# A change to a kernel

A Trainium2 kernel in raw Bass. Each change is traced through the code before it is run; then its result is given, and at the end why.

## The inputs

From the reference program:

~~~python
kernel_name = 'mk_flamingo_gated_d1_seqx_r4_45ef9e'
~~~

The reference program's inputs, by name, type and shape:

~~~text
x: float32 [4, 512, 512]
ctx_1024: float32 [4, 512, 256]
g_xattn: float32 [1]
g_ffn: float32 [1]
L0_xattn_in_proj_w: float32 [512, 256]
L0_xattn_conv_w: float32 [512, 1, 4]
L0_xattn_conv_b: float32 [512]
L0_xattn_x_proj_w: float32 [48, 512]
L0_xattn_dt_proj_w: float32 [512, 16]
L0_xattn_dt_proj_b: float32 [512]
L0_xattn_A_log: float32 [512, 16]
L0_xattn_D: float32 [512]
L0_ffn_w1: float32 [2048, 512]
L0_ffn_w2: float32 [2048, 512]
L0_ffn_w3: float32 [512, 2048]
~~~

## The kernel

This version passes the check below. Parts that the changes do not touch are left out, as marked.

~~~python
from contextlib import ExitStack
import concourse.bass as bass
from concourse import mybir
from concourse.alu_op_type import AluOpType as ALU
ACT = mybir.ActivationFunctionType
AX = mybir.AxisListType
F32 = mybir.dt.float32
BF16 = mybir.dt.bfloat16
F8 = mybir.dt.float8e4
F16 = mybir.dt.float16
P = 128
NB, L, DM = 4, 512, 512
DC = 256
NS, RANK = 16, 16
NE = DM // P
KC = DC // P
FF = 2048
KF = FF // P
NCH = FF // 512
TAPS = 4
WCOLS = DM * FF // P
GN = 2
STEPS = NS // GN
PER = NE * STEPS
ALL = NB * PER
NH = 6
LEAD = 4
MAGIC = 12582912.0
MAGIC16 = 1536.0
FRONT = {1: -1, 2: 8, 3: 17}
TOTAL = 19
PAIR = {2: 25, 3: 37, 4: 49, 5: 64, 6: 87, 7: 99}
ROWS = RANK + 2 * NS
WC = 2048
NW = 3 * WCOLS // WC
SPLIT = (2, 3)
HALF = L // 2
END = 13
SLOTS = ALL - LEAD + 1
TILE = (38, 44, 50, 56, 70, 76, 82, 88, 94, 100, 106, 112, 118, 124, 130, 136)
def tile_slot(i):
    return TILE[i]
BY_VECTOR = (14, 16, 25, 45, 49, 53, 62, 67, 68, 73, 77, 84, 90, 94, 115, 122)
def c_by_vector(k):
    return k in BY_VECTOR
def split(k):
    return k // PER in SPLIT
# ... lines 48 to 51 left out
    def did(self, ins, mark=None):
        ins.then_inc(self.sem, self.step)
        self.n += self.step
        if mark is not None:
            self.at[mark] = self.n
    def now(self):
        return self.sem, self.n
    def of(self, mark):
        return self.sem, self.at[mark] if self.known else self.at.get(mark, self.step)
def build(nc, book, x, ctx_t, in_w, xp_w, dt_w, weights, consts, out):
    u_dram = nc.dram_tensor("u_scratch", [NB, P, NE, L], F32).ap()
    xd_dram = nc.dram_tensor("xd_scratch", [NB, ROWS, L], F32).ap()
    with ExitStack() as ctx:
        def sb(name, shape, dt=F32):
            return ctx.enter_context(nc.sbuf_tensor(name, shape, dt))
        def sem(name):
            return ctx.enter_context(nc.semaphore(name))
        def line(name):
            return Line(sem("s_" + name), book, name)
        def loads(name):
            return Line(sem("d_" + name), book, name, 16)
# ... lines 73 to 85 left out
        dbank = [ctx.enter_context(nc.psum_tensor(f"da{i}", [P, GN, L], F32)) for i in range(2)]
        bank_y, bank_a, bank_b, bank_t = [ctx.enter_context(nc.psum_tensor(f"bank_{n}", [P, 512], F32))
# ... lines 88 to 157 left out
        PV, PA, PG = line("prep_vector"), line("prep_scalar"), line("prep_pool")
        FV, FA, FP = line("front_vector"), line("front_scalar"), line("front_tensor")
        GV, GA, GP = line("softplus_vector"), line("softplus_scalar"), line("dt_proj_tensor")
        HA, HG = line("state_scalar"), line("state_pool")
        CV = line("vector_products")
        BV, BP = line("first_products"), line("first_rows_of_b")
        ZV, ZA, ZG, ZP = line("z_vector"), line("z_scalar"), line("z_pool"), line("z_tensor")
        WV, WA, WP = line("weight_vector"), line("weight_scalar"), line("weight_tensor")
        YV, YA = line("y_vector"), line("y_scalar")
        MV, MA, MP, MG = line("mlp_vector"), line("mlp_scalar"), line("mlp_tensor"), line("mlp_pool")
# ... lines 168 to 171 left out
        def where(k):
            return k // PER, k // STEPS % NE, k % STEPS
# ... lines 174 to 176 left out
        def quarters(of):
            return of.rearrange("p (n t) -> p n t", n=4)
        def flat(of):
            return of.rearrange("p a b -> p (a b)")
        def u_at(b, e):
            return u_s[:, e, :] if b else u2[e]
        def in_bank(b, e):
            return bank_y if b == 1 and e == 0 else conv_bank(e)
        def conv_bank(e):
            return (bank_b, bank_a)[e % 2]
# ... lines 187 to 204 left out
        def dt_bank(g):
            return (bank_a, bank_b, bank_a, bank_t)[g] if g < NE else (bank_a, bank_b)[g % 2]
# ... lines 207 to 264 left out
        def dt_scalar(act, g):
            act.wait_ge(*GP.of(("dt", g)))
            ins = act.activation(dt2[g % 4], dt_bank(g)[:, :], ACT.Softplus)
            if g:
                GA.did(ins)
                ins = act.activation(dt_bank(g)[:, :], dt_bank(g)[:, :], ACT.Softplus)
            GA.did(ins, ("dt", g))
        def du_vector(v, g):
            v.wait_ge(*GA.of(("dt", g)))
            if g >= NE:
                v.wait_ge(*d_u[g // 2 % 2].of(g // 2))
                v.wait_ge(s_m1, m1_done(STEPS * (g - 3) - 1))
            GV.did(v.tensor_tensor(du2[g % 4], dt_bank(g)[:, :] if g else dt2[0], u2[g % 4], ALU.mult), ("du", g))
# ... lines 278 to 336 left out
                FV.did(v.scalar_tensor_tensor(out=u_s[:, e, :], in0=conv_bank(e)[:, :], scalar=1.0, in1=vbuf[e % 2],
                                              op0=ALU.add, op1=ALU.mult), ("u", b, e))
        def front_tensor(pe, b, k):
            e, odd = (k - FRONT[b]) // 2, (k - FRONT[b]) % 2
            if 0 <= e < NE and not odd:
                if e == 0:
                    pe.wait_ge(*d_ctx[b % 2].of(b))
                if b == 1 and e == 1:
                    pe.wait_ge(*GV.of(("du", 2)))
                    pe.wait_ge(*BV.of(2))
                elif e >= 2:
                    pe.wait_ge(*FV.of(("u", b, e - 2)))
                elif b > 1:
                    pe.wait_ge(*FV.of(("u", b - 1, e + 2)))
                in_proj(pe, b, e, in_bank(b, e))
            if 0 <= e < NE and odd:
                conv_tensor(pe, b, e)
            if 0 <= e - 1 < NE and odd:
                x_proj(pe, b, e - 1)
        def row_statistics(v, i):
            b, t = i // NE, i % NE
            if t == 0:
                if b == 0:
                    v.wait_ge(*d_x.of(0))
                else:
                    v.wait_ge(*d_stage[(1, 2, 0)[b - 1]].of(("x", b)))
            rows = (xin[:, t, :], *(stage[n][:, t * L:(t + 1) * L] for n in (1, 2, 0)))[b]
            ZV.did(v.bn_stats(xbn[:, i % 4, :], rows), ("rows", i))
            if i:
                v.wait_ge(*ZV.of(("rows", i - 1)))
                ZV.did(v.bn_aggr(xmv[:, i - 1, :], xbn[:, (i - 1) % 4, :]))
            if i == 15:
                v.wait_ge(*ZV.of(("rows", i)))
                ZV.did(v.bn_aggr(xmv[:, i, :], xbn[:, i % 4, :]), "rows")
        def variance_scalar(act):
            act.wait_ge(*ZV.of("rows"))
            act.wait_ge(*PV.of("consts"))
            ZA.did(act.activation(rstd_h, xmv[:, :, 1], ACT.Identity, bias=eps), "var")
        def z_scales(act, b):
            n = slice(NE * b, NE * (b + 1))
            if b == 0:
                act.wait_ge(*ZG.of("rstd"))
                act.activation(rstd_h, rstd, ACT.Copy, scale=0.5)
            for i in range(NE * b, NE * (b + 1)):
                ins = act.activation(zmr[:, i:i + 1], xmv[:, i, 0:1], ACT.Copy, scale=rstd[:, i:i + 1])
            ZA.did(ins)
            act.wait_ge(*ZA.now())
            act.activation(zbias[:, n], zmr[:, n], ACT.Copy, scale=-1.0)
            ZA.did(act.activation(zbias_h[:, n], zmr[:, n], ACT.Copy, scale=-0.5), ("scales", b))
        def z_slot(i):
            return (26, 28, 30, 31, 36, 42, 48, 54, 68, 74, 80, 86, 98, 104, 110, 117)[i]
        def z_turn_slot(i):
            b, q = i // NE, i % NE
            return z_slot(i) + (1 if b == 0 else 2)
        def z_turned_by(i):
            return i - NE if i < NE * (NB - 1) else i - NE + 1
        def z_turned_in(i):
            return i + NE if i < 2 * NE else i + NE - 1 if 2 * NE < i < 3 * NE + 1 else None
        def z_parts(i):
            b, q = i // NE, i % NE
            if b not in SPLIT:
                return [(slice(0, L), i, xin[:, q, :])]
            h, p = q // 2, q % 2
            return [(slice(HALF * j, HALF * (j + 1)), NE * b + 2 * p + j,
                     xin[:, 2 * p + j, HALF * h:HALF * (h + 1)]) for j in range(2)]
        def z_at(i):
            return xr if i < NE else gbuf[:, i % NE, :]
        def z_scalar(act, i):
            b, q = i // NE, i % NE
            if i == 0:
                act.wait_ge(*GV.of(("du", NE + 1)))
            elif b == 0:
                act.wait_ge(*ZP.of(("zt", i - 1)))
            else:
                if q == 0:
                    act.wait_ge(*d_x.of(b))
                act.wait_ge(*MA.of(("xr", i - NE)))
                if i == NE:
                    act.wait_ge(*GV.of(("du", NE)))
                else:
                    act.wait_ge(*MV.of(("g", z_turned_by(i) - 1, NCH - 1)))
            act.wait_ge(*ZA.of(("scales", b)))
            for part, n, rows in z_parts(i):
                act.activation(z_at(i)[:, part], rows, ACT.Identity, bias=zbias[:, n:n + 1], scale=rstd[:, n:n + 1])
                ins = act.activation((bank_a if b else bank_b)[:, part], rows, ACT.Tanh,
                                     bias=zbias_h[:, n:n + 1], scale=rstd_h[:, n:n + 1])
            ZA.did(ins, ("z", i))
        def z_vector(v, i):
            v.wait_ge(*ZA.of(("z", i)))
            ZV.did(v.scalar_tensor_tensor(out=z_at(i), in0=(bank_a if i >= NE else bank_b)[:, :], scalar=1.0,
                                          in1=z_at(i), op0=ALU.add, op1=ALU.mult), ("zz", i))
        def z_turn_tensor(pe, i):
            b, q = i // NE, i % NE
            pe.wait_ge(*ZV.of(("zz", i)))
            if i == 0:
                pe.wait_ge(*FA.of(("xd", NB - 1)))
            elif b == 0:
                pe.wait_ge(*YV.of(("p", i - 1)))
            else:
                pe.wait_ge(*MA.of(("xqT", z_turned_by(i))))
            for c in range(NE):
                mm = pe.transpose(bank_t[:, c * P:(c + 1) * P], z_at(i)[:, c * P:(c + 1) * P], ident[:, :])
            ZP.did(mm, ("zt", i))
        def z_turn_scalar(act, i):
            act.wait_ge(*ZP.of(("zt", i)))
            if i == NE:
                act.wait_ge(*WV.of("gx"))
            ZA.did(act.activation(gbuf[:, i % NE, :], bank_t[:, :], ACT.Identity, scale=gx_h), ("gT", i))
# ... lines 445 to 458 left out
        def gate(v, g):
            b, q = g // NE, g % NE
            v.wait_ge(s_sum, STEPS * (g + 1))
            v.wait_ge(*ZA.of(("gT", g)))
            YV.did(v.tensor_tensor(bank_y[:, :], bank_y[:, :], gbuf[:, q, :], ALU.mult))
            if b in SPLIT:
                h, p = q // 2, q % 2
                if p == 0:
                    for t in (2 * h, 2 * h + 1):
                        v.wait_ge(*d_out[t].of(NE * (b - 2) + t))
                v.wait_ge(*YV.now())
                to, rows = [of[:, 2 * h:2 * h + 2, 2 * p * P:2 * (p + 1) * P].rearrange("p c (j d) -> p j c d", j=2)
                            for of in (x2[b % 2], xin)]
                YV.did(v.tensor_tensor(to, bank_y[:, :].rearrange("p (j c d) -> p j c d", j=2, c=2), rows, ALU.add),
                       ("y", g))
                return
            if g == NE:
                v.wait_ge(*WA.of(("sign", NW - 1)))
            v.wait_ge(*YV.now())
            YV.did(v.tensor_tensor(columns(x2[b % 2], q), by_rows(bank_y[:, :]), columns(xin, q), ALU.add), ("y", g))
# ... lines 479 to 576 left out
        def second_half(k):
            return k < ALL and split(k) and where_split(k)[1] == 1
        def carried(g_, k):
            b, h, q, n = where_split(k)
            if n == 0:
                g_.wait_ge(*HA.of(("gain", b)))
                g_.wait_ge(*HA.of(PER * b + 4 * q + 3))
                HG.did(g_.tensor_tensor(hl[:, q, :], hl[:, q, :], gain[:, q, :], ALU.mult), ("carried", k))
# ... lines 585 to 672 left out
        def times_c(g_, k):
            b, q, s = where(k)
            g_.wait_ge(s_scan, k + 1)
            if split(k):
                b, h, q, n = where_split(k)
                t = slice(HALF * h, HALF * (h + 1))
                if h == 0:
                    g_.wait_ge(*HA.of(k))
                    if q == 0:
                        g_.wait_ge(*d_cc[n // GN].of(b))
                        g_.wait_ge(*d_cc[n // GN + 1].of(b))
                ins = g_.tensor_tensor(quarters(flat(hh[k % NH])), quarters(flat(hh[k % NH])), cc[:, n:n + 4, t],
                                       ALU.mult)
            else:
                if q == 0:
                    g_.wait_ge(*d_cc[s].of(b))
                ins = g_.tensor_tensor(hh[k % NH][:, :, :], hh[k % NH][:, :, :], cc[:, s * GN:(s + 1) * GN, :],
                                       ALU.mult)
            ins.then_inc(s_m2, 1)
# ... lines 692 to 731 left out
        LAST = NB * NE - 1
# ... lines 733 to 774 left out
        def cfac_pool(g_, i, n):
            t = i % NE
            g_.wait_ge(*MA.of(("v1", i)))
            MG.did(g_.tensor_tensor(cfac[:, t:t + n], v1[:, t:t + n], nhalf[:, 0:n], ALU.pow), ("cfac", i))
# ... lines 779 to 792 left out
        def rows_scalar(act, i, n):
            c = slice(i % NE, i % NE + n)
            act.wait_ge(*MV.of(("amx", i + n - 1)))
            if i == 0:
                act.wait_ge(*WV.of("gx"))
            if at_end(i):
                MA.did(act.activation(sah[:, c], amx[:, c], ACT.Copy, scale=m1), ("sah", i))
                MA.did(act.activation(kk[:, c], amx[:, c], ACT.Copy, scale=m2))
            else:
                act.activation(sah[:, c], amx[:, c], ACT.Copy, scale=m1h)
                MA.did(act.activation(asq[:, c], amx[:, c], ACT.Square), ("sah", i + n - 1))
                act.wait_ge(*MA.now())
                MA.did(act.activation(kk[:, c], asq[:, c], ACT.Copy, scale=m12h))
            act.wait_ge(*MA.now())
            MA.did(act.activation(k2[:, c], kk[:, c], ACT.Square, scale=FF ** -0.5), ("k2", i + n - 1))
# ... lines 808 to 813 left out
        def xt_tensor(pe, i):
# ... lines 815 to 830 left out
            MP.did(mm, ("xT", i))
        def xqt_scalar(act, i):
            act.wait_ge(*MP.of(("xT", i)))
            MA.did(act.activation(xqT[i % 2].rearrange("p a b -> p (a b)"), half_words(bank_x(i))[:, 0:512], ACT.Identity,
                                  bias=nmagic16), ("xqT", i))
# ... lines 836 to 891 left out
        def square_scalar(act, i):
            act.wait_ge(*MV.of(("h", i, NCH - 1)))
            MA.did(act.activation(view(room, 4096, 1024).bitcast(BF16), h_all(i), ACT.Square,
                                  accum_out=ssq[:, 0:1]), ("sq", i))
            act.wait_ge(*MA.now())
            act.wait_ge(*MA.of(("k2", rows_by(i))))
            mean_square(act, i, 0, True)
# ... lines 899 to 923 left out
        def rk_scalar(act, i):
            act.wait_ge(*MG.of(("rh", i)))
            MA.did(act.activation(rk, rh, ACT.Copy, scale=kk[:, i % NE:i % NE + 1]), ("rk", i))
        def scale_vector(v, i):
            v.wait_ge(*MV.of(("peak", i)))
            v.wait_ge(*MA.of(("rk", i)))
            MV.did(v.tensor_scalar(hm, am1, rk, 1e-5, ALU.mult, ALU.max), ("hm", i))
            v.wait_ge(*MV.now())
            MV.did(v.reciprocal(hinv, hm))
            v.wait_ge(*MV.now())
            MV.did(v.tensor_scalar(csh, hinv, rk, 127.0, ALU.mult, ALU.mult), ("csh", i))
        def fin_scalar(act, i):
            act.wait_ge(*MV.of(("hm", i)))
            MA.did(act.activation(fin[i % 2], hm, ACT.Copy, scale=g3d), ("fin", i))
# ... lines 938 to 953 left out
        def hq_scalar(act, i, half):
            if half == 0:
                act.wait_ge(*MV.of(("csh", i)))
            h = h_at(i)[:, 2 * half:2 * half + 2, :].rearrange("p a b -> p (a b)")
            MA.did(act.activation(h16_at(i, half), h, ACT.Identity, bias=magic16, scale=csh), ("hq", i, half))
        def rh_pool(g_, i):
            g_.wait_ge(*MA.of(("v2", i)))
            MG.did(g_.tensor_tensor(rh, v2_at(i), nhalf[:, 0:1], ALU.pow), ("rh", i))
# ... lines 962 to 973 left out
        def ht_tensor(pe, i, r):
            if i == LAST:
                pe.wait_ge(*(MA if r < 2 else MG).of(("hq", i, r)))
                if r == 0:
                    pe.wait_ge(*turned_by(i - 1, 0).of(("hqT", i - 1, 0)))
                elif r == 1:
                    pe.wait_ge(*MA.of(("xqT", i)))
                elif r == 2:
                    pe.wait_ge(*turned_by(i - 1, 1).of(("hqT", i - 1, 1)))
                else:
                    pe.wait_ge(*MA.of(("th", i, 3)))
            else:
                pe.wait_ge(*(MG if at_end(i) or i == END - 1 and r else MA).of(("hq", i, r)))
                if i >= END:
                    pe.wait_ge(*turned_by(i - 1, r).of(("hqT", i - 1, r)))
                elif i == END - 1:
                    if r:
                        pe.wait_ge(s_scan, ALL)
                    else:
                        pe.wait_ge(*MA.of(("xqT", i + 1)))
                elif r:
                    pe.wait_ge(*MA.of(("hqT", i, 0)))
                elif i == NE - 1:
                    pe.wait_ge(*MV.of(("out", i - 1)))
                elif z_turned_in(i + 1) is not None:
                    pe.wait_ge(*ZA.of(("gT", z_turned_in(i + 1))))
                else:
                    pe.wait_ge(*MA.of(("xqT", i + 1)))
            n, rows = hq_part(i, r)
            for j in range(n):
                mm = pe.transpose(half_words(bank_h(i, r))[:, j * P:(j + 1) * P], rows[:, j * P:(j + 1) * P], ident16[:, :])
            MP.did(mm, ("hT", i, r))
# ... lines 1006 to 1011 left out
        def hqt_scalar(act, i, r):
            act.wait_ge(*MP.of(("hT", i, r)))
            if r == 0 and i:
                act.wait_ge(*MP.of(("o", i - 1)))
            to, rows = hqt_part(i, r)
            MA.did(act.activation(to, rows, ACT.Identity, bias=nmagic16), ("hqT", i, r))
# ... lines 1018 to 1045 left out
        TILES = range(NB * NE)
        TURNS = [(0, NE, PER), (NE, NE, 2 * PER), (2 * NE, 2, 2 * PER + 16), (2 * NE + 2, 2, 3 * PER),
# ... lines 1048 to 1050 left out
        with nc.Block() as block:
# ... lines 1052 to 1169 left out
                            if k == last_use(b - 1, s) - LEAD + 1:
                                load_bb(b, s)
                            if k == last_use(b - 1, s) + 1:
                                load_cc(b, s)
                        if k == PER * b + 1:
                            sp.wait_ge(*x_done(NE * b - 1))
                            d_x.did(sp.dma_start(xin[:, :, :], x_rows(b)), b)
                    for i in range(END - 1):
                        if k == turned(i) + 3:
                            store_out(i)
                for i in range(END - 1, NB * NE):
                    store_out(i)
                for t in range(NE):
                    sp.wait_ge(*d_out[t].of(NE * (NB - 1) + t))
            @block.gpsimd
            def _(g_):
                for e in range(NE):
                    g_.memset(xpad0[e][:, 0:3], 0.0)
                for i in range(2):
                    ins = g_.memset(xpad[i][:, 0:3], 0.0)
                PG.did(ins, "xpad")
                g_.memset(xdt[:, :], 1.0)
                PG.did(g_.memset(xd[:, :], 1.0), "ones_row")
                PG.did(g_.memset(ident[:, :], 0.0))
                g_.wait_ge(*PG.now())
                PG.did(g_.affine_select(out=ident[:, :], in_=ident[:, :], compare_op=ALU.not_equal, fill=1.0,
                                        base=0, pattern=[[-1, P]], channel_multiplier=1), "ident")
                PG.did(g_.memset(ones[:, :], 1.0), "ones")
                for k in range(2, LEAD):
                    times_b(g_, k)
                for k in range(0, 38):
                    for first, n, done in TURNS:
                        if k == done + 4:
                            cfac_pool(g_, first, n)
                    if k < ALL and not c_by_vector(k):
                        times_c(g_, k)
                    if k + LEAD < ALL:
                        times_b(g_, k + LEAD)
                    if k == 10:
                        g_.wait_ge(*ZA.of("var"))
                        g_.wait_ge(*PV.of("consts"))
                        ZG.did(g_.tensor_tensor(rstd, rstd_h, nhalf, ALU.pow), "rstd")
                for k in range(38, 80):
                    if k < ALL and not c_by_vector(k):
                        times_c(g_, k)
                    if second_half(k + LEAD - 1):
                        add_state(g_, k + LEAD - 1)
                    if second_half(k + LEAD):
                        carried(g_, k + LEAD)
                    for i in range(END):
                        if k == tile_slot(i) + 6:
                            rh_pool(g_, i)
                    if k + LEAD < ALL:
                        times_b(g_, k + LEAD)
                    for first, n, done in TURNS:
                        if k == done + 4:
                            cfac_pool(g_, first, n)
                for k in range(80, SLOTS):
                    for i in range(END):
                        if k == tile_slot(i) + 6:
                            rh_pool(g_, i)
                    if k < ALL and not c_by_vector(k):
                        times_c(g_, k)
                    if second_half(k + LEAD - 1):
                        add_state(g_, k + LEAD - 1)
                    if second_half(k + LEAD):
                        carried(g_, k + LEAD)
                    for first, n, done in TURNS:
                        if k == done + 4:
                            cfac_pool(g_, first, n)
                    if k + LEAD < ALL:
                        times_b(g_, k + LEAD)
                times_c(g_, 125)
                times_c(g_, 126)
                times_c(g_, 127)
                hq_pool(g_, 12, 1)
                cfac_pool(g_, 14, 1)
                cfac_pool(g_, 15, 1)
                rh_pool(g_, 13)
                hq_pool(g_, 13, 0)
                hq_pool(g_, 13, 1)
                rh_pool(g_, 14)
                hq_pool(g_, 14, 0)
                hq_pool(g_, 14, 1)
                rh_pool(g_, 15)
                hq_last(g_, MG, 15, 2)
                hq_last(g_, MG, 15, 3)
            @block.scalar
            def _(act):
                act.wait_ge(*d_const.of("all"))
                PA.did(act.activation(a_neg, a_neg, ACT.Exp), "a")
                PA.did(act.activation(gates, gates, ACT.Tanh), "gates")
                act.preload_act_table_set("silu_and_others")
                first_front_scalar(act)
                act.preload_act_table_set("softplus")
                x_dbl_scalar(act, 0)
                dt_scalar(act, 0)
                exp(act, 0)
                exp(act, 1)
                dt_scalar(act, 1)
                dt_scalar(act, 2)
                dt_scalar(act, 3)
                exp(act, 2)
                exp(act, 3)
                for k in range(0, 38):
                    if k + LEAD - 2 < ALL:
                        keep_state(act, k + LEAD - 2)
                    for i in range(NW):
                        if k == round_slot(i) and rounded_by_scalar(i):
                            weight_round_scalar(act, i)
# ... lines 1280 to 1283 left out
                    for first, n, done in TURNS:
                        if k == done + 3:
                            center_scalar(act, first, n)
                    for b in (1, 2, 3):
                        front_scalar(act, b, k)
                    if k == 9:
                        variance_scalar(act)
                    for i in range(NW):
                        if k == sign_slot(i):
                            weight_sign(act, i)
                    for b in (1, 2, 3):
                        if k == FRONT[b] + 9:
                            x_dbl_scalar(act, b)
                    for n in PAIR:
                        if k == PAIR[n]:
                            dt_scalar(act, 2 * n)
                            dt_scalar(act, 2 * n + 1)
                    for i in range(END + 1):
                        if k == tile_slot(i) - 2:
                            xr_scalar(act, i)
                    for b in range(NB):
                        if k == (13, 34, 66, 94)[b]:
                            z_scales(act, b)
                    for i in TILES:
                        if k == z_slot(i):
                            z_scalar(act, i)
                    for i in range(END + 1):
                        if k == tile_slot(i) - 1:
                            xqt_scalar(act, i)
                    for first, n, done in TURNS:
                        if k == done + 5:
                            rows_scalar(act, first, min(n, END - first))
                            if first + n > END:
                                rows_scalar(act, END, 1)
                    for i in range(0, NW, 2):
                        if k == sum_slot(i):
                            weight_sum(act, i)
                for k in range(38, 80):
                    for i in range(END):
                        c = k - tile_slot(i) - 1
                        if 0 <= c < NCH:
                            tanh_scalar(act, i, c)
                    if k + LEAD - 2 < ALL:
                        keep_state(act, k + LEAD - 2)
                    for i in range(END - 1):
                        if k == tile_slot(i) + 9:
                            hqt_scalar(act, i, 1)
                    if k + LEAD < ALL:
                        exp(act, k + LEAD)
                    for i in range(END - 1):
                        if k == tile_slot(i) + 8:
                            hqt_scalar(act, i, 0)
                    for first, n, done in TURNS:
                        if k == done + 3:
                            center_scalar(act, first, n)
                    for i in range(END + 1):
                        if k == tile_slot(i) - 2:
                            xr_scalar(act, i)
                    for n in PAIR:
                        if k == PAIR[n]:
                            dt_scalar(act, 2 * n)
                            dt_scalar(act, 2 * n + 1)
                    for i in range(END):
                        if k == tile_slot(i) + 7:
                            hq_scalar(act, i, 0)
                            hq_scalar(act, i, 1)
                            fin_scalar(act, i)
                    for i in range(END):
                        if k == tile_slot(i) + 4:
                            square_scalar(act, i)
                    for i in range(END):
                        if k == tile_slot(i) + 6:
                            rk_scalar(act, i)
                    for b in range(NB):
                        if k == (13, 34, 66, 94)[b]:
                            z_scales(act, b)
                    for i in TILES:
                        if i >= NE and k == z_turn_slot(i):
                            z_turn_scalar(act, i)
                    for i in TILES:
                        if k == z_slot(i):
                            z_scalar(act, i)
                    for i in range(END + 1):
                        if k == tile_slot(i) - 1:
                            xqt_scalar(act, i)
                    for first, n, done in TURNS:
                        if k == done + 5:
                            rows_scalar(act, first, min(n, END - first))
                            if first + n > END:
                                rows_scalar(act, END, 1)
                    for b in SPLIT:
                        if k == PAIR[2 * b + 1] + 1:
                            state_gain(act, b)
                for k in range(80, SLOTS):
                    for first, n, done in TURNS:
                        if k == done + 3:
                            center_scalar(act, first, n)
                    for i in range(END):
                        c = k - tile_slot(i) - 1
                        if 0 <= c < NCH:
                            tanh_scalar(act, i, c)
                    if c_by_vector(k + LEAD - 2):
                        keep_state(act, k + LEAD - 2)
                    if k + LEAD < ALL:
                        exp(act, k + LEAD)
                    if k + LEAD - 2 < ALL and not c_by_vector(k + LEAD - 2):
                        keep_state(act, k + LEAD - 2)
                    for i in range(END + 1):
                        if k == tile_slot(i) - 2:
                            xr_scalar(act, i)
                    for n in PAIR:
                        if k == PAIR[n]:
                            dt_scalar(act, 2 * n)
                            dt_scalar(act, 2 * n + 1)
                    for i in range(END):
                        if k == tile_slot(i) + 7:
                            hq_scalar(act, i, 0)
                            hq_scalar(act, i, 1)
                            fin_scalar(act, i)
                    for i in range(END - 1):
                        if k == tile_slot(i) + 9:
                            hqt_scalar(act, i, 1)
                    for i in range(END - 1):
                        if k == tile_slot(i) + 8:
                            hqt_scalar(act, i, 0)
                    for first, n, done in TURNS:
                        if k == done + 5:
                            rows_scalar(act, first, min(n, END - first))
                            if first + n > END:
                                rows_scalar(act, END, 1)
                    for i in range(END):
                        if k == tile_slot(i) + 4:
                            square_scalar(act, i)
                    for i in range(END):
                        if k == tile_slot(i) + 6:
                            rk_scalar(act, i)
                    for i in TILES:
                        if k == z_slot(i):
                            z_scalar(act, i)
                    for i in range(END + 1):
                        if k == tile_slot(i) - 1:
                            xqt_scalar(act, i)
                    for i in TILES:
                        if i >= NE and k == z_turn_slot(i):
                            z_turn_scalar(act, i)
                    for b in range(NB):
                        if k == (13, 34, 66, 94)[b]:
                            z_scales(act, b)
                    for b in SPLIT:
                        if k == PAIR[2 * b + 1] + 1:
                            state_gain(act, b)
                act.preload_act_table_set("silu_and_others")
                tanh_scalar(act, 13, 0)
                hq_scalar(act, 12, 0)
                fin_scalar(act, 12)
                tanh_scalar(act, 13, 1)
                hqt_scalar(act, 12, 0)
                tanh_scalar(act, 13, 2)
                center_scalar(act, 14, 1)
                center_scalar(act, 15, 1)
                rows_scalar(act, 14, 1)
                xr_scalar(act, 14)
                tanh_scalar(act, 13, 3)
                xqt_scalar(act, 14)
                square_end(act, 13, 1)
                square_end(act, 13, 2)
                square_end(act, 13, 3)
                tanh_scalar(act, 14, 0)
                tanh_scalar(act, 14, 1)
                hqt_scalar(act, 13, 0)
                xr_scalar(act, 15)
                rows_scalar(act, 15, 1)
                tanh_scalar(act, 14, 2)
                xqt_scalar(act, 15)
                hqt_scalar(act, 13, 1)
                tanh_scalar(act, 14, 3)
                square_end(act, 14, 1)
                square_end(act, 14, 2)
                square_end(act, 14, 3)
                tanh_scalar(act, 15, 0)
                tanh_scalar(act, 15, 1)
                tanh_scalar(act, 15, 2)
                square_end(act, 15, 1)
                hqt_scalar(act, 14, 0)
                tanh_scalar(act, 15, 3)
                square_end(act, 15, 2)
                square_end(act, 15, 3)
                hq_last(act, MA, 15, 0)
                hq_last(act, MA, 15, 1)
                hqt_scalar(act, 15, 0)
                hqt_scalar(act, 15, 1)
            @block.tensor
            def _(pe):
# ... lines 1477 to 1481 left out
                        pe.wait_ge(*d_w[1].of("all"))
                    if e >= 2:
                        pe.wait_ge(*FA.of(("ev", 0, e - 2)))
                    in_proj(pe, 0, e, (bank_a, bank_b)[e % 2])
                pe.wait_ge(*d_in.of("all"))
                for e in range(NE):
                    if e == 0:
                        front_tensor(pe, 1, FRONT[1])
                    if e == 2:
                        warm(pe, 1, bank_b)
                    x_proj(pe, 0, e)
                dt_proj(pe, 0)
                for n in range(2 * GN):
                    spread_tensor(pe, n)
                for g in range(1, NE):
                    dt_proj(pe, g)
                for k in range(0, 38):
                    for i in range(END + 1):
                        if k == tile_slot(i) - 1:
                            xt_tensor(pe, i)
                    if 0 <= k - 1 < ALL:
                        sums(pe, k - 1)
                    for n in PAIR:
                        if k == PAIR[n]:
                            dt_proj(pe, 2 * n)
                            dt_proj(pe, 2 * n + 1)
                    for b in (1, 2, 3):
                        front_tensor(pe, b, k)
                    if k == TOTAL:
                        pe.wait_ge(*PG.of("ones"))
                        weight_total(pe)
                    for i in TILES:
                        if k == z_turn_slot(i):
                            z_turn_tensor(pe, i)
                for k in range(38, 80):
                    if 0 <= k - 1 < ALL:
                        sums(pe, k - 1)
                    for i in range(END + 1):
                        if k == tile_slot(i) - 1:
                            xt_tensor(pe, i)
                    for i in range(END - 1):
                        if k == tile_slot(i) + 9:
                            ht_tensor(pe, i, 1)
                    for i in range(END - 1):
                        if k == tile_slot(i) + 10:
                            out_tensor(pe, i, (0, 1))
                    for i in TILES:
                        if k == z_turn_slot(i):
                            z_turn_tensor(pe, i)
                    for i in range(END - 1):
                        if k == tile_slot(i) + 8:
                            ht_tensor(pe, i, 0)
                    for n in PAIR:
                        if k == PAIR[n]:
                            dt_proj(pe, 2 * n)
                            dt_proj(pe, 2 * n + 1)
                    for i in range(END + 1):
                        c = k - tile_slot(i)
                        if 0 <= c < NCH:
                            a_tensor(pe, i, c)
                    for i in range(END - 1):
                        if k == tile_slot(i) + 10:
                            out_tensor(pe, i, (2, 3))
                    for i in range(END + 1):
                        c = k - tile_slot(i)
                        if 0 <= c < NCH:
                            b_tensor(pe, i, c)
                for k in range(80, SLOTS):
                    if 0 <= k - 1 < ALL:
                        sums(pe, k - 1)
                    for n in PAIR:
                        if k == PAIR[n]:
                            dt_proj(pe, 2 * n)
                            dt_proj(pe, 2 * n + 1)
                    for i in range(END - 1):
                        if k == tile_slot(i) + 9:
                            ht_tensor(pe, i, 1)
                    for i in range(END - 1):
                        if k == tile_slot(i) + 8:
                            ht_tensor(pe, i, 0)
                    for i in range(END - 1):
                        if k == tile_slot(i) + 10:
                            out_tensor(pe, i, (0, 1))
                    for i in range(END + 1):
                        if k == tile_slot(i) - 1:
                            xt_tensor(pe, i)
                    for i in TILES:
                        if k == z_turn_slot(i):
                            z_turn_tensor(pe, i)
                    for i in range(END + 1):
                        c = k - tile_slot(i)
                        if 0 <= c < NCH:
                            a_tensor(pe, i, c)
                    for i in range(END - 1):
                        if k == tile_slot(i) + 10:
                            out_tensor(pe, i, (2, 3))
                    for i in range(END + 1):
                        c = k - tile_slot(i)
                        if 0 <= c < NCH:
                            b_tensor(pe, i, c)
                sums(pe, 125)
                sums(pe, 124)
                ab_tensor(pe, 13, 1)
                sums(pe, 126)
                sums(pe, 127)
                ht_tensor(pe, 12, 0)
                ab_tensor(pe, 13, 2)
                ab_tensor(pe, 13, 3)
                ht_tensor(pe, 12, 1)
                out_tensor(pe, 12, (0, 1))
                xt_tensor(pe, 14)
                out_tensor(pe, 12, (2, 3))
                ab_tensor(pe, 14, 0)
                ab_tensor(pe, 14, 1)
                ht_tensor(pe, 13, 0)
                ab_tensor(pe, 14, 2)
                xt_tensor(pe, 15)
                ht_tensor(pe, 13, 1)
                ab_tensor(pe, 14, 3)
                ab_tensor(pe, 15, 0)
                ab_tensor(pe, 15, 1)
                out_tensor(pe, 13)
                ab_tensor(pe, 15, 2)
                ht_tensor(pe, 14, 0)
                ab_tensor(pe, 15, 3)
                ht_tensor(pe, 14, 1)
                out_tensor(pe, 14)
                ht_tensor(pe, 15, 2)
                ht_tensor(pe, 15, 0)
# ... lines 1611 to 1614 left out
            def _(v):
# ... lines 1616 to 1647 left out
                for e in (2, 3):
                    for j in range(TAPS):
                        PV.did(v.tensor_scalar(diag_w[:, e, j, :], ident[:, :], cw[:, e, j:j + 1], None, ALU.mult),
                               "diag_w")
                du_vector(v, 0)
                for k in range(2):
                    first_products(v, GN * k)
                    first_products(v, GN * k + 1)
                    scan(v, k)
                for g in range(1, NE):
                    du_vector(v, g)
                scan(v, 2)
                for k in range(0, 38):
                    if k + LEAD - 1 < ALL:
                        scan(v, k + LEAD - 1)
                    if k + LEAD - 1 < ALL and c_by_vector(k + LEAD - 1):
                        times_c_vector(v, k + LEAD - 1)
                    for i in range(16):
                        if k == 1 + i // 3:
                            row_statistics(v, i)
                    for b in (1, 2, 3):
                        front_vector(v, b, k)
                    for first, n, done in TURNS:
                        if k == done + 2:
                            for i in range(first, first + n):
                                stats_vector(v, i)
                            for i in range(first, first + n):
                                aggr_vector(v, i)
                    for i in range(NW):
                        if k == round_slot(i) and not rounded_by_scalar(i):
                            weight_round(v, i, k + LEAD)
                    for i in range(NE):
                        if k == z_turn_slot(i):
                            y_first(v, i)
                    for i in TILES:
                        if k == z_slot(i):
                            z_vector(v, i)
                    for first, n, done in TURNS:
                        if k == done + 3:
                            rows_vector(v, first, n)
                    if k == TOTAL:
                        weight_mean(v)
                    for i in range(1, NW, 2):
                        if k == sum_slot(i):
                            weight_sum_vector(v, i)
                    for n in PAIR:
                        if k == PAIR[n]:
                            du_vector(v, 2 * n)
                            du_vector(v, 2 * n + 1)
                for k in range(38, 80):
                    for i in range(END):
                        if k == tile_slot(i) + 7:
                            scale_vector(v, i)
                    for i in range(END):
                        c = k - tile_slot(i) - 1
                        if 0 <= c < NCH:
                            gated_vector(v, i, c)
                    if k % STEPS == 0 and PER < k <= ALL:
                        gate(v, k // STEPS - 1)
                    if k + LEAD - 1 < ALL:
                        scan(v, k + LEAD - 1)
                    if k + LEAD - 1 < ALL and c_by_vector(k + LEAD - 1):
                        times_c_vector(v, k + LEAD - 1)
                    for first, n, done in TURNS:
                        if k == done + 3:
                            rows_vector(v, first, n)
                    for first, n, done in TURNS:
                        if k == done + 2:
                            for i in range(first, first + n):
                                stats_vector(v, i)
                            for i in range(first, first + n):
                                aggr_vector(v, i)
                    for i in range(END):
                        if k == tile_slot(i) + 4:
                            peak_vector(v, i)
                    for i in range(END - 1):
                        if k == tile_slot(i) + 10:
                            out_vector(v, i)
                    for i in TILES:
                        if k == z_slot(i):
                            z_vector(v, i)
                    for n in PAIR:
                        if k == PAIR[n]:
                            du_vector(v, 2 * n)
                            du_vector(v, 2 * n + 1)
                for k in range(80, SLOTS):
                    for i in range(END):
                        if k == tile_slot(i) + 7:
                            scale_vector(v, i)
                    if k % STEPS == 0 and PER < k <= ALL:
                        gate(v, k // STEPS - 1)
                    for first, n, done in TURNS:
                        if k == done + 2:
                            for i in range(first, first + n):
                                stats_vector(v, i)
                            for i in range(first, first + n):
                                aggr_vector(v, i)
                    for i in range(END):
                        c = k - tile_slot(i) - 1
                        if 0 <= c < NCH:
                            gated_vector(v, i, c)
                    if k + LEAD - 1 < ALL:
                        scan(v, k + LEAD - 1)
                    for first, n, done in TURNS:
                        if k == done + 3:
                            rows_vector(v, first, n)
                    for i in range(END):
                        if k == tile_slot(i) + 4:
                            peak_vector(v, i)
                    for i in range(END - 1):
                        if k == tile_slot(i) + 10:
                            out_vector(v, i)
                    for i in TILES:
                        if k == z_slot(i):
                            z_vector(v, i)
                    for n in PAIR:
                        if k == PAIR[n]:
                            du_vector(v, 2 * n)
                            du_vector(v, 2 * n + 1)
                    if k + LEAD - 1 < ALL and c_by_vector(k + LEAD - 1):
                        times_c_vector(v, k + LEAD - 1)
                scale_vector(v, 12)
                gated_vector(v, 13, 0)
                gated_vector(v, 13, 1)
                gate(v, 15)
                stats_vector(v, 14)
                aggr_vector(v, 14)
                gated_vector(v, 13, 2)
                stats_vector(v, 15)
                aggr_vector(v, 15)
                rows_vector(v, 14, 1)
                hqt_vector(v, 12, 1)
                peak_end(v, 13, 1)
                gated_vector(v, 13, 3)
                peak_end(v, 13, 2)
                peak_end(v, 13, 3)
                scales_vector(v, 13, 0)
                scales_vector(v, 13, 1)
# ... lines 1786 to 1811 left out
def kernel(**inputs):
# ... lines 1813 to 1815 left out
    def blocks(a, n):
        return np.ascontiguousarray(a.reshape(n, P, -1).transpose(1, 0, 2).reshape(P, -1))
# ... lines 1818 to 1836 left out
    for known in (False, True):
        book["known"] = known
        nc = bacc.Bacc("TRN2", target_bir_lowering=False, num_devices=1)
        args = [nc.dram_tensor(n, list(a.shape), F32, kind="ExternalInput").ap() for n, a in arrays.items()]
        out = nc.dram_tensor("out", [NB, L, DM], F32, kind="ExternalOutput").ap()
# ... lines 1842 to 1845 left out
~~~

## The check

Each version is built for the chip and then run in the instruction-level simulator with its race detector on. The run must end, and the outputs must be finite and agree with the reference within bounds. A version can fail by a data race, a semaphore race, a deadlock, NaN or inf, wrong values, a read of memory that it has not written, or a refusal by the build. The simulator fills memory that was never written with NaN and refuses most reads of bytes that still belong to an earlier tile.

## Change 1, to the kernel above

~~~diff
--- before.py
+++ after.py
@@ -384,10 +384,9 @@
             act.activation(zbias[:, n], zmr[:, n], ACT.Copy, scale=-1.0)
             ZA.did(act.activation(zbias_h[:, n], zmr[:, n], ACT.Copy, scale=-0.5), ("scales", b))
         def z_slot(i):
-            return (26, 28, 30, 31, 36, 42, 48, 54, 68, 74, 80, 86, 98, 104, 110, 117)[i]
+            return (26, 28, 30, 31, 36, 43, 48, 55, 69, 75, 81, 86, 98, 105, 111, 117)[i]
         def z_turn_slot(i):
-            b, q = i // NE, i % NE
-            return z_slot(i) + (1 if b == 0 else 2)
+            return (27, 29, 31, 32, 38, 44, 50, 56, 70, 76, 82, 88, 100, 106, 112, 119)[i]
         def z_turned_by(i):
             return i - NE if i < NE * (NB - 1) else i - NE + 1
         def z_turned_in(i):
@@ -1217,7 +1216,7 @@
                     if second_half(k + LEAD):
                         carried(g_, k + LEAD)
                     for i in range(END):
-                        if k == tile_slot(i) + 6:
+                        if k == tile_slot(i) + 5:
                             rh_pool(g_, i)
                     if k + LEAD < ALL:
                         times_b(g_, k + LEAD)
@@ -1226,7 +1225,7 @@
                             cfac_pool(g_, first, n)
                 for k in range(80, SLOTS):
                     for i in range(END):
-                        if k == tile_slot(i) + 6:
+                        if k == tile_slot(i) + 5:
                             rh_pool(g_, i)
                     if k < ALL and not c_by_vector(k):
                         times_c(g_, k)
@@ -1331,7 +1330,7 @@
                     if k + LEAD < ALL:
                         exp(act, k + LEAD)
                     for i in range(END - 1):
-                        if k == tile_slot(i) + 8:
+                        if k == tile_slot(i) + 7:
                             hqt_scalar(act, i, 0)
                     for first, n, done in TURNS:
                         if k == done + 3:
@@ -1343,8 +1342,8 @@
                         if k == PAIR[n]:
                             dt_scalar(act, 2 * n)
                             dt_scalar(act, 2 * n + 1)
-                    for i in range(END):
-                        if k == tile_slot(i) + 7:
+                    for i in range(END - 1):
+                        if k == tile_slot(i) + 6:
                             hq_scalar(act, i, 0)
                             hq_scalar(act, i, 1)
                             fin_scalar(act, i)
@@ -1352,7 +1351,7 @@
                         if k == tile_slot(i) + 4:
                             square_scalar(act, i)
                     for i in range(END):
-                        if k == tile_slot(i) + 6:
+                        if k == tile_slot(i) + 5:
                             rk_scalar(act, i)
                     for b in range(NB):
                         if k == (13, 34, 66, 94)[b]:
@@ -1360,12 +1359,12 @@
                     for i in TILES:
                         if i >= NE and k == z_turn_slot(i):
                             z_turn_scalar(act, i)
+                    for i in range(END + 1):
+                        if k == tile_slot(i) - 1:
+                            xqt_scalar(act, i)
                     for i in TILES:
                         if k == z_slot(i):
                             z_scalar(act, i)
-                    for i in range(END + 1):
-                        if k == tile_slot(i) - 1:
-                            xqt_scalar(act, i)
                     for first, n, done in TURNS:
                         if k == done + 5:
                             rows_scalar(act, first, min(n, END - first))
@@ -1395,8 +1394,8 @@
                         if k == PAIR[n]:
                             dt_scalar(act, 2 * n)
                             dt_scalar(act, 2 * n + 1)
-                    for i in range(END):
-                        if k == tile_slot(i) + 7:
+                    for i in range(END - 1):
+                        if k == tile_slot(i) + 6:
                             hq_scalar(act, i, 0)
                             hq_scalar(act, i, 1)
                             fin_scalar(act, i)
@@ -1404,7 +1403,7 @@
                         if k == tile_slot(i) + 9:
                             hqt_scalar(act, i, 1)
                     for i in range(END - 1):
-                        if k == tile_slot(i) + 8:
+                        if k == tile_slot(i) + 7:
                             hqt_scalar(act, i, 0)
                     for first, n, done in TURNS:
                         if k == done + 5:
@@ -1415,14 +1414,14 @@
                         if k == tile_slot(i) + 4:
                             square_scalar(act, i)
                     for i in range(END):
-                        if k == tile_slot(i) + 6:
+                        if k == tile_slot(i) + 5:
                             rk_scalar(act, i)
+                    for i in range(END + 1):
+                        if k == tile_slot(i) - 1:
+                            xqt_scalar(act, i)
                     for i in TILES:
                         if k == z_slot(i):
                             z_scalar(act, i)
-                    for i in range(END + 1):
-                        if k == tile_slot(i) - 1:
-                            xqt_scalar(act, i)
                     for i in TILES:
                         if i >= NE and k == z_turn_slot(i):
                             z_turn_scalar(act, i)
@@ -1529,7 +1528,7 @@
                         if k == z_turn_slot(i):
                             z_turn_tensor(pe, i)
                     for i in range(END - 1):
-                        if k == tile_slot(i) + 8:
+                        if k == tile_slot(i) + 7:
                             ht_tensor(pe, i, 0)
                     for n in PAIR:
                         if k == PAIR[n]:
@@ -1557,7 +1556,7 @@
                         if k == tile_slot(i) + 9:
                             ht_tensor(pe, i, 1)
                     for i in range(END - 1):
-                        if k == tile_slot(i) + 8:
+                        if k == tile_slot(i) + 7:
                             ht_tensor(pe, i, 0)
                     for i in range(END - 1):
                         if k == tile_slot(i) + 10:
@@ -1695,8 +1694,8 @@
                             du_vector(v, 2 * n)
                             du_vector(v, 2 * n + 1)
                 for k in range(38, 80):
-                    for i in range(END):
-                        if k == tile_slot(i) + 7:
+                    for i in range(END - 1):
+                        if k == tile_slot(i) + 6:
                             scale_vector(v, i)
                     for i in range(END):
                         c = k - tile_slot(i) - 1
@@ -1731,8 +1730,8 @@
                             du_vector(v, 2 * n)
                             du_vector(v, 2 * n + 1)
                 for k in range(80, SLOTS):
-                    for i in range(END):
-                        if k == tile_slot(i) + 7:
+                    for i in range(END - 1):
+                        if k == tile_slot(i) + 6:
                             scale_vector(v, i)
                     if k % STEPS == 0 and PER < k <= ALL:
                         gate(v, k // STEPS - 1)
~~~

### Trace

1. The hunks, in order.
- `z_slot`: i = 5, 7, 8, 9, 10, 13, 14 move one slot later (43, 55, 69, 75, 81, 105, 111). Touches `gbuf`, `bank_a`, ZA, ZV.
- `z_turn_slot`: becomes a table. Touches `bank_t`, ZP.
- Pool, both loops: `rh_pool` moves from T+6 to T+5, with T = `tile_slot(i)`. Touches `rh`, MG.
- Scalar, loop 38..79: `hqt_scalar(i, 0)` T+8 to T+7; `hq_scalar` and `fin_scalar` T+7 to T+6 over `range(END - 1)`; `rk_scalar` T+6 to T+5; `xqt_scalar` goes before `z_scalar`.
- Scalar, loop 80..124: the same four moves.
- Tensor, both loops: `ht_tensor(i, 0)` T+8 to T+7. Touches `bank_h`, MP.
- Vector, both loops: `scale_vector` T+7 to T+6 over `range(END - 1)`. Touches `hm`, `hinv`, `csh`.
No allocation, operand or instruction form changes.

2. Does the `z_turn_slot` table differ from the old formula? Old: 26+1, 28+1, 30+1, 31+1 = 27, 29, 31, 32, then 36+2 = 38, 44, 50, 56, 70, 76, 82, 88, 100, 106, 112, 119. These equal the table, so every z turn keeps its slot.

3. Are calls lost or doubled? ALL = 128, SLOTS = 125, so k ends at 124. Tile 12 has T = 118: old T+7 = 125 never fired, new T+6 = 124 would, and `range(END - 1)` stops at 11, leaving the tail's `scale_vector(v, 12)` and `hq_scalar(act, 12, 0)` single. `rh_pool` and `rk_scalar` for tile 12 move from 124 to 123, still inside. Tile 6 (T = 76) gives 81, 82, 83; tile 5 (T = 76 is index 5, TILE[5] = 76; TILE[6] = 82) is that case, so the correction is: tile 5 gives 81, 82, 83 in the last loop, tile 4 (T = 70) gives 75, 76, 77 in the middle loop. `z_slot(10)` = 81 lies in the last loop. Each call occurs once.

4. The scale chain, tile 0. `square_scalar` at 42 posts `("v2", 0)` through `mean_square` (left out). `rh_pool` at 43 waits on it, `rk_scalar` at 43 waits `MG.of(("rh", i))`, `scale_vector` at 44 waits `("peak", i)` (slot 42) and `("rk", i)`, `hq_scalar` at 44 waits `("csh", i)`. On Pool the instructions before `rh_pool` at 43 need `s_scan` 44 and Scalar work of earlier slots. `scale_vector` is first in its Vector slot. The chain runs forward. The single buffers `rk`, `csh`, `hm` are reused six slots later, and reader and writer moved together: `rk(i+1)` follows `hq(i)`, which waited for `("csh", i)`.

5. `hqt_scalar(i, 0)` at T+7 waits `act.wait_ge(*MP.of(("hT", i, r)))`, and `ht_tensor(pe, i, 0)` at T+7 has its own waits. For r = 0 and i < 12 the branch is `i == NE - 1` on `("out", i - 1)`, else `z_turned_in(i + 1) is not None` on `pe.wait_ge(*ZA.of(("gT", z_turned_in(i + 1))))`, else `("xqT", i + 1)`. The question is whether Scalar issues that `gT` before it blocks on `hT`.

6. The slots by hand, with `z_turned_in(j)` = j+4 for j < 8, None for 8, j+3 for 9..12.
- i = 0: gT 5 at 44, hqt at 45.
- i = 1: gT 6 at 50, hqt at 51.
- i = 2: gT 7 at 56, hqt at 57.
- i = 3: `("out", 2)` at 60, hqt at 63.
- i = 4, 5, 6: gT 9, 10, 11 at 76, 82, 88; hqt at 77, 83, 89.
- i = 7: `z_turned_in(8)` is None, so `("xqT", 8)` at 93; hqt at 95.
- i = 8: gT 12 at 100, hqt at 94+7 = 101.
- i = 9, 10: gT 13, 14 at 106, 112; hqt at 107, 113.
- i = 11: `z_turned_in(12)` = 15, gT 15 at slot 119, and hqt at 112+7 = 119. The same slot.

7. Slot 119 on Scalar, last loop. The order is `center_scalar`, `tanh_scalar(12, 0)`, `keep_state`, `exp`, then the `tile_slot(i) + 7` block with `hqt_scalar(act, 11, 0)`, and only near the end `if i >= NE and k == z_turn_slot(i): z_turn_scalar(act, i)` for i = 15. So Scalar meets `act.wait_ge(*MP.of(("hT", 11, 0)))` before it issues the activation marked `("gT", 15)`. The Trainium skill, "PSUM — Partial Sum Buffer", states that the ScalarE queue is strict FIFO, so nothing behind that wait can run. In the passing code hqt(11, 0) sat at 120, one slot after gT 15.

8. Slot 119 on Tensor. The order is `sums(118)`, the T+9 block (no tile has T = 110), then `ht_tensor(pe, 11, 0)`. For i = 11: not LAST (15), not `i >= END`, not `END - 1` (12), r is 0, not `NE - 1`, so it waits on `ZA.of(("gT", 15))`. `z_turn_tensor(pe, 15)` comes later in the same slot and posts `("zt", 15)`, which `z_turn_scalar` needs before `gT`. Tensor thus waits on a value that depends on its own later transposes. ZA is incremented only by Scalar's marked instructions, and with `known` True the wait value is the count at `("gT", 15)` exactly, which no earlier increment reaches. The cycle: Tensor hT(11, 0) needs gT 15; gT 15 needs zt 15 behind it on Tensor, and also stands behind hqt(11, 0) on Scalar, which needs hT(11, 0). It holds on every schedule.

9. An earlier cycle around the moved z slots? Slot 43: Tensor `xt_tensor(1)`, Scalar `xqt_scalar(1)` then `z_scalar(5)`, which waits `("xr", 1)` at 42 and `("g", 0, 3)`, from `gated_vector` at 42. Vector `z_vector(5)` at 43 precedes slot 44, where `z_turn_tensor(5)` waits `("zz", 5)` and `("xqT", 1)`, both at 43. `z_scalar(8)` at 69 waits `("g", 3, 3)` at 60 and `d_x.of(2)`, loaded at 65. `z_scalar(13)` at 105 waits `("g", 9, 3)` at 104. All point backward.

10. `bank_a` under the later z. `z_scalar(5)` writes it at 43, `z_vector` reads it at 43, and `a_tensor(1, 0)` follows at 44; `z_turn_tensor(5)` with its wait on `("zz", 5)` stands before `a_tensor` in slot 44 in both loops. For i = 10, 81 and 82 match likewise. `dt_proj` at 49, 87, 99 meets z slots 48, 86, 98, which did not move. The waits of `a_tensor` and `dt_proj` are left out.

11. `bank_h` and the `hqT` buffer. `ht_tensor(i, 0)` keeps its wait on `gT`, which orders it after the last read of `bank_t` by that z turn; `hqt_scalar` keeps `("o", i - 1)`, posted at T(i-1)+10 = T+4, before T+7. `hq` at T+6 writes `h16_at`, whose place is left out, as are `bank_h` and `hq_part`; whether the earlier write overlaps a live reader cannot be read from the printed lines.

12. Weighing. The printed lines show no race or illegal operand in slots 38 to 118; a race through the unseen `h16_at` layout is possible only. The cycle at slot 119 between `ht_tensor(pe, 11, 0)`, `z_turn_tensor(pe, 15)` and `hqt_scalar(act, 11, 0)` is certain. The forecast is that the build succeeds and the run stops in a deadlock there.

Verdict before the run: it deadlocks (chance of passing: 2 in 100).

### Result

The version deadlocked.

~~~text
DeadlockException: Deadlock detected!
simulate(): machine quiescent with 33 timeline(s) still parked — deadlock:
  core 0 I-1035: parked on SemWait { wait: SyncWait { sync_type: semaphore, id: 145, ant_name: Some("s_sum"), wait_mode: sem_ge_imm, wait_value: Some(120), wait_reg: None }, receive_overhead_ns: 35 }
  core 0 I-2461: parked on SemWait { wait: SyncWait { sync_type: semaphore, id: 172, ant_name: Some("s_mlp_tensor"), wait_mode: sem_ge_imm, wait_value: Some(145), wait_reg: None }, receive_overhead_ns: 4 }
  core 0 I-324: parked on SemWait { wait: SyncWait { sync_type: semaphore, id: 170, ant_name: Some("s_mlp_vector"), wait_mode: sem_ge_imm, wait_value: Some(231), wait_reg: None }, receive_overhead_ns: 0 }
[cut]
~~~

## Trying a fix

Steps 6 to 8 found this fault. In the message, the `s_sum` wait for 120 fits Pool's `times_b(g_, 125)`: Tensor posted no sum after `sums(118)`. The 145 on `s_mlp_tensor` is likely the wait of `hqt_scalar(act, 11, 0)`. Only z turn 15 must come a slot earlier.

~~~diff
--- before.py
+++ after.py
@@ -387,5 +387,5 @@
             return (26, 28, 30, 31, 36, 43, 48, 55, 69, 75, 81, 86, 98, 105, 111, 117)[i]
         def z_turn_slot(i):
-            return (27, 29, 31, 32, 38, 44, 50, 56, 70, 76, 82, 88, 100, 106, 112, 119)[i]
+            return (27, 29, 31, 32, 38, 44, 50, 56, 70, 76, 82, 88, 100, 106, 112, 118)[i]
         def z_turned_by(i):
             return i - NE if i < NE * (NB - 1) else i - NE + 1
~~~

With the turn at 118, Tensor posts `zt` 15 and Scalar `gT` 15 before either reaches the tile 11 calls at 119. The turn's own waits, `("zz", 15)` and `("xqT", 12)`, are both met by slot 117, and it precedes `a_tensor(pe, 12, 0)` just as turn 13 precedes tile 10 at 106. The risk left is a race or cycle behind the left-out waits of `a_tensor` and `h16_at`, which the deadlock may have hidden. Chance of passing: 84 in 100.

The patched version passed the check.

The pass confirms that turning z tile 15 at slot 118 cures the cycle: its marks now precede the tile 11 calls at 119. It gives up the spare slot between `z_scalar` 15 and its turn, and keeps the change's other moves. Leaving tile 11's two calls at 120 would be another place; that was not tried. Which sum and which wait the message showed was inferred across left-out lines; the patched version was not run on a chip.

## Why change 1 failed

The rule comes from the code: a wait must not depend on an instruction later in its own engine's stream. Before the change, `ht_tensor(pe, 11, 0)` and `hqt_scalar(act, 11, 0)` ran at T+8 = 120, one slot after the turn at 119, and that slot protected them. A chip would hang too (not run): the Trainium skill, "Debugging Trainium Hangs", lists unsatisfiable semaphore waits as a cause of hangs.

The trace in hindsight. Steps 6 to 8 decided it: tabulating `z_turned_in(i + 1)` for every tile exposed the one collision at slot 119, and step 8 closed the cycle inside Tensor's own stream.

Step 3 has one false phrase, "Tile 6 (T = 76)": TILE[6] = 82, and 76 belongs to tile 5, as the step itself corrected. Step 7 has two calls in the wrong order: at slot 119, k + LEAD - 2 = 121 is not in `BY_VECTOR`, so `keep_state` follows `exp`; both still precede `hqt_scalar`, and the cycle is unaffected. Step 8 says that only marked instructions increment ZA, but `ZA.did(ins)` in `z_scales` has no mark; that increment is part of the count, so the wait for the value at `("gT", 15)` is unaffected. Steps 4 and 11 assume six slots between tiles, but tiles 3 and 4 (56 and 70) are 14 apart, so `("o", 3)` falls at 66, not T+4 = 74; this only widens the margin.

Step 4 rested on the left-out `mean_square` and `peak_vector`, step 10 on the left-out waits of `a_tensor` and `dt_proj`, and step 11 on the left-out `h16_at`, `bank_h` and `hq_part`. The patched version keeps all those moves and passed, so the simulator reported no race there. The runs showed no second fault.

To carry over. When a hand-scheduled step is moved, tabulate for every tile the slot of each mark it waits on, including table entries that break the regular spacing. Where producer and waiter land in one slot, check their issue order on each engine.
